# A change to a kernel

A Trainium2 kernel in raw Bass. Each change is traced through the code before it is run; then its result is given, and at the end why.

## The inputs

From the reference program:

~~~python
kernel_name = 'mk_seq_preln_d2_jaxref_r8_545c63'
~~~

The reference program's inputs, by name, type and shape:

~~~text
L0_attn_h_t: float32 [2, 1024, 128]
L0_attn_W_DQ: float32 [128, 32]
L0_attn_b_DQ: float32 [32]
L0_attn_W_UQ: float32 [32, 1024]
L0_attn_b_UQ: float32 [1024]
L0_attn_W_DKV: float32 [128, 32]
L0_attn_b_DKV: float32 [32]
L0_attn_W_UK: float32 [32, 1024]
L0_attn_b_UK: float32 [1024]
L0_attn_W_UV: float32 [32, 1024]
L0_attn_b_UV: float32 [1024]
L0_attn_W_QR: float32 [32, 256]
L0_attn_b_QR: float32 [256]
L0_attn_W_KR: float32 [128, 32]
L0_attn_b_KR: float32 [32]
L0_attn_W_O: float32 [1024, 128]
L0_attn_b_O: float32 [128]
L0_ffn_gate_w: float32 [8, 128]
L0_ffn_expert_gate: float32 [8, 352, 128]
L0_ffn_expert_up: float32 [8, 352, 128]
L0_ffn_expert_down: float32 [8, 128, 352]
L0_ffn_shared_gate: float32 [352, 128]
L0_ffn_shared_up: float32 [352, 128]
L0_ffn_shared_down: float32 [128, 352]
L1_attn_w_qkv: float32 [128, 384]
L1_attn_w_out: float32 [128, 128]
L1_ffn_Wr: float32 [128, 8]
L1_ffn_br: float32 [8]
L1_ffn_W1: float32 [8, 128, 128]
L1_ffn_b1: float32 [8, 128]
L1_ffn_W2: float32 [8, 128, 128]
L1_ffn_b2: float32 [8, 128]
~~~

## The kernel

This version passes the check below. Parts that the changes do not touch are left out, as marked.

~~~python
from contextlib import ExitStack
import numpy as np
import concourse.bass as bass
from concourse import mybir
ALU = mybir.AluOpType
ACT = mybir.ActivationFunctionType
AX_X = mybir.AxisListType.X
F32 = mybir.dt.float32
F32R = mybir.dt.float32r
BF16 = mybir.dt.bfloat16
I32 = mybir.dt.int32
P = 128
D = 128
B, S = 2, 1024
T = B * S
NT = T // P
TS = S // P
CH = 512
NCH = T // CH
TC = CH // P
# ... lines 21 to 27 left out
QH = S // CH
# ... lines 29 to 35 left out
TOPK = 2
NB = TS * TOPK + E0 - 1
# ... lines 38 to 45 left out
HG = 4
# ... lines 47 to 71 left out
def max_slots(u):
# ... lines 73 to 82 left out
    return [[p if p and p[0] < U0 else None for p in row] + [None] * (5 - len(row)) for row in slots]
# ... lines 84 to 94 left out
            parts = [((i0, 0, P), (i0 + 2, P, 3 * P)), ((i0 + 1, 0, 2 * P),), ((i0 + 3, 0, CH),)]
        else:
            parts = [((i, 0, CH),) for i in range(i0, i0 + TC)]
        tiles += [(r, c, p) for r in range(HG) for p in parts]
    return tiles
MX1 = [maxima1(u) for u in range(U1)]
MX1_FROM = [{(i0, c): [m[1] == c and m[2][0][0] // TC * TC == i0 for m in MX1[u]].index(True)
             for i0, c in ((TC, 1), (TC, 0), (0, 0))} for u in range(U1)]
MX1_END = [[sum(len(m[2]) for m in MX1[u][:s + 1]) for s in range(len(MX1[u]))] for u in range(U1)]
N_MX1, NMX1 = len(MX1[0]), MX1_END[0][-1]
MX1_SPLIT = [MX1_FROM[u][(0, 0) if half_of(u, 1) == 0 else (TC, 1)] for u in range(U1)]
def first_bank(s):
    if s < MX1_SPLIT[0]:
        return (6, 4, 5)[s % 3]
    return (0, 1, 6)[s % 3] if s < 32 else s % 2
BANK_BEFORE = [max([n for n in range(s) if first_bank(n) == first_bank(s)], default=None) for s in range(N_MX1)]
LAST_IN_CTX_BANK = max(s for s in range(N_MX1) if first_bank(s) == 6)
FIRST_AHEAD, SECOND_AHEAD = 18, 2
SPLIT1_STEP = (MX1_SPLIT[1] + HG - 1) // HG
def first_slot(u, place):
    if u:
        return MX1_SPLIT[u] + place + 2 * HG
    steps, rest = K1_SPLIT[0] * HG, (K1 - K1_SPLIT[0]) * HG
    if place < steps:
        return FIRST_AHEAD + (N_MX1 - FIRST_AHEAD) * place // steps
    return N_MX1 + SECOND_AHEAD + -(-(place - steps) * (N_MX1 - HG - SECOND_AHEAD) // rest)
NSTACK1 = 2 * (HG + 1)
STACK1_KEYS = {0: (1, 1, 0), 1: (1, 1, 2), 4: (2, 0, 0), 5: (2, 0, 2)}
FRONT_MIX, FRONT_STATS, FRONT_RSTD, FRONT_XN = ((28, 29), (33, 34)), (30, 35), ((31, 32), (36, 37)), (33, 38)
FRONT_TURN, FRONT_QKV = (33, 39), (34, 40)
FIRST_KEYS, FIRST_QUERIES, FIRST_MAX = 41, 43, 44
FIRST_KEY_COPIES = {41: (0, 1), 42: (2, 3)}
SECOND_TURN = {(0, 6, 1): 2, (1, 6, 0): 3}
# ... lines 128 to 134 stand in the diff
W_EXP1 = 3 * D + 1
OUT_TURN, OUT_MM = {(2, 0): 0, (2, 1): 1}, {(3, 1): 0, (4, 0): 1}
LAST_TURN, ROUTE_AT, CHOOSE_AT = {(6, 1): 0, (8, 0): 1}, (7, 0), (8, 1)
OUT_ADD_AT, ROUTE_DVE_AT = {3: 0, 4: 1}, 7
N_NORM = 2 * TC + 5 + 3 * NEWTON
class Steps:
    def __init__(self, sem):
        self.sem, self.n = sem, 0
    def mark(self, ins):
        ins.then_inc(self.sem, 1)
        self.n += 1
        return self.n
def build(nc, d, out):
    with ExitStack() as ctx:
        def sb(name, shape, dt=F32):
            return ctx.enter_context(nc.sbuf_tensor(name, shape, dt))
        def sem(name):
            return ctx.enter_context(nc.semaphore(name))
        ps = ctx.enter_context(nc.psum_tensor("ps", [P, 8, CH], F32))
        ps_wide, ps_pair, ps_ctx, ps_misc = ps[:, 0:4, :], ps[:, 4:6, :], ps[:, 6, :], ps[:, 7, :]
        MAX0_BANKS, TURN0_BANK, DEN_BANK, ST0_BANKS, CTX_BANK = (0, 1, 7), 2, 3, (4, 5), 6
        MAX1_BANKS, ST1_BANKS, TURN1_BANK = (0, 1), (2, 3, 4, 5), 7
        MAX0_BANKS_FIRST = (4, 5, 7)
        PREP_BANKS, VO_BANK, VO_BIAS_BANK, CKV_BANK, Z0_BANKS_FIRST = (0, 1), 6, 3, 1, (2, 3)
        XNT_BANKS, CQ_BANKS, KV_BANKS, TURN0_BANKS_FIRST = (4, 5, 0, 0), (6, 0, 6, 6), (7, 1, 2, 3), (4, 5, 2, 3)
        x = sb("x", [P, NT, D])
        xn = sb("xn", [P, NT, D])
        xs, ys = ([nc.dram_tensor(f"{n}{b}", (NQ * QUAD * P, D), F32, kind="Internal").ap() for b in range(B)]
                  for n in ("to_experts", "of_experts"))
        xnT = sb("xnT", [P, T])
        stats = sb("stats", [P, NT, 6])
        mv = sb("mv", [P, NT, 2])
        lnv = sb("lnv", [P, 5, NT])
# ... lines 168 to 195 left out
        key_stack1 = [stacks[:, i * HG * S:(i + 1) * HG * S].rearrange("p (r n) -> p r n", r=HG) for i in range(2)]
# ... lines 197 to 203 left out
        first_rows, last_rows = (xnT[:, i * S:(i + 1) * S].rearrange("p (t k n) -> p t k n", t=TC, k=TOPK) for i in range(2))
        moved_rows = xn[:, TS:NT, :].rearrange("p (t k) n -> p t k n", k=TOPK)
        gathered = [first_rows, moved_rows, first_rows, last_rows]
# ... lines 207 to 215 left out
        share = sb("share", [P, NT, TOPK])
# ... lines 217 to 223 left out
        slot_f = sb("slot_f", [P, TOPK, TS])
        slot_i = sb("slot_i", [P, B, TOPK, TS], I32)
        slot_n = sb("slot_n", [P, 3, TOPK, TS], I32)
# ... lines 227 to 248 left out
                    vo[:].rearrange("p c g n -> p (c g n)")]
        wr = sb("wr", [P, E1])
        br = sb("br", [1, E1])
        rt = wm[0:1, 3, 4 * D:4 * D + 6 * B * E1].rearrange("p (a b e) -> p a b e", a=6, b=B)
        rt64 = wm[0:1, 3, 0:2 * B * E1 * E1].rearrange("p (a b e j) -> p a b e j", a=2, b=B, e=E1)
        ecount = sb("ecount", [1, E1])
        idx_f = sb("idx_f", [1, B, 2])
        idx_i = sb("idx_i", [1, B, 2], I32)
        experts1 = wm[:, 0:E1, WCOLS - W_EXP1:WCOLS]
        chosen = wm[:, 4:4 + B * TOPK, 0:W_EXP1].rearrange("p (b k) n -> p b k n", b=B)
        half_b2 = wm[:, E0, 0:B * D].rearrange("p (b n) -> p b n", b=B)
        x_in = [sem(f"x_in{i}") for i in range(NCH)]
        w0_in, wm_in, w1_in, exp1_in, out_done = map(sem, ("w0_in", "wm_in", "w1_in", "exp1_in", "out_done"))
        proj_in, zmap_in, vo_in = map(sem, ("proj_in", "zmap_in", "vo_in"))
        consts = sem("consts")
        identr_ok, ones_ok, fixed = sem("identr_ok"), sem("ones_ok"), sem("fixed")
        rows_fixed = sem("rows_fixed")
        ln_stats, ln_aggr, ln_var, ln_root, ln_step, half_step, ln_xn, ln_turn, ln_xT = map(
            sem, ("ln_stats", "ln_aggr", "ln_var", "ln_root", "ln_step", "half_step", "ln_xn", "ln_turn", "ln_xT"))
        prep_mm, prep_done = sem("prep_mm"), sem("prep_done")
        cq_mm, cq_hi, cq_lo, kv_mm, kv_done, ckv_mm, ckv_done = map(
            sem, ("cq_mm", "cq_hi", "cq_lo", "kv_mm", "kv_done", "ckv_mm", "ckv_done"))
        cq_copied, ctx_T, rden_ok, pair_add, den_mm, bias_add = map(sem, ("rden_ok", "cq_copied", "ctx_T", "pair_add", "den_mm", "bias_add"))
        v_copied, ctx1_T, ctx1_turn = map(sem, ("v_copied", "ctx1_T", "ctx1_turn"))
        v_ones = sem("v_ones")
        z_mm, z_hi, z_lo, mx_neg_ok, mx_ok, mx1_ok = map(sem, ("z_mm", "z_hi", "z_lo", "mx_neg_ok", "mx_ok", "mx1_ok"))
        s_mm, max_done, m_split, m_turn, m_rows = map(sem, ("s_mm", "max_done", "m_split", "m_turn", "m_rows"))
        st_mm, exp_done, pv_mm, ctx_out = map(sem, ("st_mm", "exp_done", "pv_mm", "ctx_out"))
        o_mm, o_add = map(sem, ("o_mm", "o_add"))
        gate_mm, gate_step, gate_exp, gate_sub = map(sem, ("gate_mm", "gate_step", "gate_exp", "gate_sub"))
        chosen_in, count_mm, slot_ok, block_ok = map(sem, ("chosen_in", "count_mm", "slot_ok", "block_ok"))
        xs_zero, scattered = sem("xs_zero"), [sem(f"scattered{b}") for b in range(B)]
        x_load, y_store = ([sem(f"{n}{i}") for i in range(2)] for n in ("x_load", "y_store"))
# ... lines 282 to 288 stand in the diff
        w_early_ok, w_hi_ok, w_lo_ok = map(sem, ("w_early_ok", "w_hi_ok", "w_lo_ok"))
        norm_step, norm_xn, norm_turn, norm_xT = map(sem, ("norm_step", "norm_xn", "norm_turn", "norm_xT"))
        qkv_mm, qk_out, v_out = map(sem, ("qkv_mm", "qk_out", "v_out"))
        pool_rope_mul, pool_rope = map(sem, ("pool_rope_mul", "pool_rope"))
        staged, stack_turn, stacked = map(sem, ("staged", "stack_turn", "stacked"))
        keys_zero = [sem(f"keys_zero{i}") for i in range(2)]
        stage_fixed = sem("stage_fixed")
        s1_mm, max1_done, m1_split, m1_turn, m1_rows = map(
            sem, ("s1_mm", "max1_done", "m1_split", "m1_turn", "m1_rows"))
        st1_mm, masked1, exp1_done, pv1_mm, ctx1_out = map(sem, ("st1_mm", "masked1", "exp1_done", "pv1_mm", "ctx1_out"))
        o1_turn, o1_T, o1_mm, o1_add = map(sem, ("o1_turn", "o1_T", "o1_mm", "o1_add"))
        last_step, last_xn, last_turn, last_xT = map(sem, ("last_step", "last_xn", "last_turn", "last_xT"))
        rt_mm, rt_step, idx_ok, chosen_ok, b2_step, b2_add = map(
            sem, ("rt_mm", "rt_step", "idx_ok", "chosen_ok", "b2_step", "b2_add"))
        f_mm, gelu_done, y_mm, y_add = map(sem, ("f_mm", "gelu_done", "y_mm", "y_add"))
        N_CONST = 3
        def z_bank(u, k):
            return Z0_BANKS_FIRST[k % 2] if u == 0 or (u == 1 and k < 2) else TURN0_BANK
        def max_bank(u, n):
            return MAX0_BANKS_FIRST[n % 3] if u == 0 else MAX0_BANKS[((u - 1) * NMX0 + n) % 3]
        def turn_bank(u, k):
            return TURN0_BANKS_FIRST[k] if u == 0 else TURN0_BANK
        def pt0(k, i):
            return pt[:, HQ * (k % 2) + i, :]
        def sums(u, j):
            return pair_sum[j % 2 + (2 if u >= SUMS_MOVE else 0)]
        def half_rows(u, c):
            r0 = HP * DC * ((c + u) % 2)
            return slice(r0, r0 + HP * DC)
        def ctx_rows(pp, i):
            h, c = i // QH, i % QH
            g = HP * ((c + pp) % 2) + h
            return slice(DC * g, DC * (g + 1))
# ... lines 322 to 328 left out
        def key_piece(u, r, c):
            return first_stack[:, r, :] if u == c == 0 else key_stack1[u % 2][:, r, c * CH:(c + 1) * CH]
# ... lines 331 to 350 left out
        def _(sp):
# ... lines 352 to 358 left out
            for c in range(2, NCH):
# ... lines 360 to 372 left out
            def load(q):
                b, g = q // NQ, q % NQ
                if g == 0:
                    sp.wait_ge(scattered[b], 16 * TOPK * TS)
# ... lines 377 to 397 left out
            sp.wait_ge(ed_mm, NCH)
# ... lines 399 to 401 left out
            for c in range(NCH):
                sp.wait_ge(y_add, c + 1)
                sp.dma_start(od[c], x[:, c * TC:(c + 1) * TC, :]).then_inc(out_done, 16)
            sp.wait_ge(out_done, 16 * NCH)
        @block.gpsimd
        def _(pool):
# ... lines 408 to 431 left out
            for c in range(2, NCH):
# ... lines 433 to 471 left out
            pool.wait_ge(ln_turn, NCH)
            for u in range(U0):
                for j in range(NPAIR if u + 1 < U0 else 2):
                    if u + 1 < U0:
                        pair_adds(u, j)
                    elif j == 0:
                        early_low_weights()
                    if u and j == 1:
                        contexts_out(u - 1)
                    if j == 1 and u + 1 < U0:
                        low_max(u + 1)
                    if u == 0:
                        xc = x[:, j * TC:(j + 1) * TC, :]
                        nc.gpsimd.tensor_tensor(xc, xc, vo_bias[:].unsqueeze(1).broadcast_to([P, TC, D]),
                                                ALU.add).then_inc(bias_add, 1)
                    if u in (UH - 1, UH) and j < QH:
                        if j == 0:
                            pool.wait_ge(st_mm, u * TS * HQ)
                        copy_cq((u + 1) % 2, 1, j)
            def scatter(b):
                pool.wait_ge(slot_ok, b + 1)
                for k in range(TOPK):
                    for i in range(TS):
                        nc.gpsimd.indirect_dma_start(
                            xs[b], bass.IndirectOffsetOnAxis(ap=slot_i[:, b, k, i:i + 1], axis=0),
                            xn[:, b * TS + i, :], None).then_inc(scattered[b], 16)
            def gather(c, ts=range(TC)):
                b = c // QH
                if c % QH == 0:
                    for i in range(2):
                        pool.wait_ge(y_store[i], 16 * (b + 1) * NQ // 2)
                if c == 1:
                    pool.wait_ge(scattered[1], 16 * TOPK * TS)
                if c == 2:
                    pool.wait_ge(mix_add, TC * TOPK)
                if c == 3:
                    pool.wait_ge(eu_mm, 3 * NCH)
                for t in ts:
                    for k in range(TOPK):
                        i = c % QH * TC + t
# ... lines 512 to 518 stand in the diff
            scatter(1)
            pool.wait_ge(prep_mm, 4)
            pool.wait_ge(den_mm, U0 * NPAIR)
            nc.gpsimd.memset(v1[:, :, :, :, DH:DH + 1], 1.0).then_inc(v_ones, 1)
            gather(0)
            gather(1)
            none = zero[:].unsqueeze(2).unsqueeze(3).broadcast_to([P, TS, HG, DH])
            def stage_keys(u, pp):
                if u >= 2:
                    pool.wait_ge(stack_turn, u * 4 - 5)
                stage(u, 0, kstage[pp], big[:, 1], (0, 8, 16))
            def stage_queries(u, pp):
                if u >= 2:
                    pool.wait_ge(m1_turn, u * 2 - 2)
                stage(u, 1, qstage[pp], big[:, 0], (0, 16, 8))
            def stage(u, n, dst, src, cols, ts=slice(0, TS), done=None):
                done = (u + 1) * 8 + 4 * n if done is None else done
                val = src.rearrange("p t b n -> p t (b n)")[:, ts, u * HG * DH:(u + 1) * HG * DH]
                raw = rawqk[:, n, ts].rearrange("p t (h w) -> p t h w", w=DH)
                pool.wait_ge(staged, done)
                nc.gpsimd.tensor_copy(rawqk[:, n, ts], val).then_inc(staged, 1)
                hi_a, hi_b, lo = (dst[:, ts, :, c:c + DH] for c in cols)
                pool.wait_ge(staged, done + 1)
                zeros = none[:, ts]
                nc.gpsimd.tensor_tensor(hi_a, raw, zeros, ALU.add).then_inc(staged, 1)
                if n == 1:
                    nc.gpsimd.memset(dst[:, ts, :, 3 * DH:3 * DH + 2].bitcast(F32), 0.0)
                nc.gpsimd.tensor_tensor(hi_b, raw, zeros, ALU.add).then_inc(staged, 1)
                pool.wait_ge(staged, done + 2)
                nc.gpsimd.tensor_tensor(lo, raw, hi_a.bitcast(F32), ALU.subtract).then_inc(staged, 1)
            def first_stage(c, n):
                ts = slice(c * TC, (c + 1) * TC)
                if n == 0:
                    stage(0, 0, kstage[0], big[:, 1], (0, 8, 16), ts, 8 * c)
                else:
                    stage(0, 1, qstage[0], big[:, 0], (0, 16, 8), ts, 8 * c + 4)
            def stage_values(u, pp):
                if u >= 2:
                    pool.wait_ge(pv1_mm, u * K1 - K1)
                nc.gpsimd.tensor_copy(v_cur[pp].rearrange("p t h w -> p t (h w)"),
                                      v1.rearrange("p t b h w -> p t (b h w)")
                                      [:, :, u * HG * (DH + 1):(u + 1) * HG * (DH + 1)]).then_inc(v_copied, 1)
            def mask(u, k):
                if DIAG1[u][k]:
                    pool.wait_ge(exp1_done, u * (2 * K1) + (2 * k + 2))
                for o, w in DIAG1[u][k]:
# ... lines 565 to 570 stand in the diff
                for t in range(TC):
                    nc.gpsimd.tensor_scalar(xn[:, t, :], x[:, c * TC + t, :], mv[:, c % 2 * TC + t, 0:1],
                                            norm[:, c % 2, 3, t:t + 1], ALU.subtract, ALU.mult).then_inc(norm_xn, 1)
            def pool_ropes(c, n):
                a, done = 1 - n, 2 * c + n
                i0, b, h = c % 2 * TC, c // 2, DH // 2
                qk = big[:, a, i0:i0 + TC, b, :].rearrange("p t (h w) -> p t h w", w=DH)
                space = xnT[:, c % 2 * S:(c % 2 + 1) * S] if c >= QH else half[:, 2 * a * CH:2 * (a + 1) * CH]
                scratch = space.rearrange("p (k t h w) -> p k t h w", k=2, t=TC, w=DH)
                ta, tb = scratch[:, 0], scratch[:, 1]
                def over_heads(tab, lo, hi):
# ... lines 582 to 588 stand in the diff
                nc.gpsimd.tensor_tensor(tb[:, :, :, 0:h], qk[:, :, :, h:DH], over_heads(sin, 0, h), ALU.mult).then_inc(pool_rope_mul, 1)
                nc.gpsimd.tensor_tensor(tb[:, :, :, h:DH], qk[:, :, :, 0:h], over_heads(sin, h, DH), ALU.mult).then_inc(pool_rope_mul, 1)
                pool.wait_ge(pool_rope_mul, 3 * (done + 1))
                nc.gpsimd.tensor_tensor(qk, ta, tb, ALU.add).then_inc(pool_rope, 1)
                pool.wait_ge(pool_rope, done + 1)
            pool.wait_ge(consts, N_CONST)
            pool.wait_ge(xs_zero, 16 * B * (-(-NQ * QUAD * D // (TS * P))))
            nc.gpsimd.memset(kstage[0][:, :, :, 3 * DH:3 * DH + 2].bitcast(F32), 1.0).then_inc(stage_fixed, 1)
            pool.wait_ge(stage_fixed, 1)
            for n in range(2):
                pool_ropes(0, n)
                first_stage(0, n)
            pool.wait_ge(x_turn, Q_ALL)
            nc.gpsimd.memset(kstage[1][:].bitcast(F32), 0.0).then_inc(stage_fixed, 1)
            for n in range(2):
                pool_ropes(1, n)
                first_stage(1, n)
            pool.wait_ge(v_out, TS)
            pool.wait_ge(v_ones, 1)
            stage_values(0, 0)
            pool.wait_ge(bu_mm, N_ALL)
            nc.gpsimd.memset(qstage[1][:].bitcast(F32), 0.0).then_inc(stage_fixed, 1)
            pool.wait_ge(stage_fixed, 3)
            nc.gpsimd.memset(kstage[1][:, :, :, 3 * DH:3 * DH + 2].bitcast(F32), 1.0).then_inc(stage_fixed, 1)
            pool.wait_ge(stage_fixed, 4)
# ... lines 614 to 625 stand in the diff
                    gather(3, [k - 3])
# ... lines 627 to 632 stand in the diff
                if u + 2 < U1 and u != U1 // B - 2:
                    stage_keys(u + 2, u % 2)
                for k in range(K1_SPLIT[u]):
                    mask(u, k)
                    if u == U1 // B - 2 and k == 0:
                        pool_ropes(3, 0)
                if u == U1 // B - 2:
                    stage_keys(u + 2, u % 2)
                    pool_ropes(3, 1)
                if u + 2 < U1:
                    stage_queries(u + 2, u % 2)
                if u + 1 < U1:
                    stage_values(u + 1, 1 - u % 2)
                if u == 1:
                    second_xn(3)
                    for n in range(2):
                        pool_ropes(2, n)
                for k in range(K1_SPLIT[u], K1):
                    mask(u, k)
            for b in range(B):
                pool.wait_ge(chosen_ok, TOPK * (b + 1))
                b2 = [chosen[:, b, k, 2 * D + 1:W_EXP1] for k in range(TOPK)]
                nc.gpsimd.tensor_tensor(half_b2[:, b], b2[0], b2[1], ALU.add).then_inc(b2_step, 1)
                pool.wait_ge(b2_step, 2 * b + 1)
                nc.gpsimd.tensor_scalar(half_b2[:, b], half_b2[:, b], 0.5, None, ALU.mult).then_inc(b2_step, 1)
                pool.wait_ge(b2_step, 2 * b + 2)
                for c in range(b * QH, (b + 1) * QH):
                    pool.wait_ge(last_xn, (c + 1) * TC)
                    xc = x[:, c * TC:(c + 1) * TC, :]
                    nc.gpsimd.tensor_tensor(xc, xc, half_b2[:, b].unsqueeze(1).broadcast_to([P, TC, D]),
                                            ALU.add).then_inc(b2_add, 1)
        @block.scalar
        def _(act):
# ... lines 666 to 723 left out
            def second_xnT(c):
                act.wait_ge(ln_turn, NCH + c + 1)
# ... lines 726 to 849 left out
            for i in range(N_ALL):
# ... lines 851 to 868 left out
                for c in range(NCH // B):
# ... lines 870 to 897 left out
            def choose(b):
# ... lines 899 to 901 left out
                for k in range(TOPK):
                    e = act.value_load(idx_i[0:1, b, k:k + 1], min_val=0, max_val=E1 - 1)
                    copy(chosen[:, b, k, :], experts1[:, bass.ds(e, 1), :].rearrange("p o n -> p (o n)")).then_inc(chosen_ok, 1)
            def gelu(c, k):
                if k == 0:
                    act.wait_ge(chosen_ok, TOPK * (c // QH + 1))
                act.wait_ge(f_mm, 2 * c + k + 1)
                if c == NCH - 1 and k == 0:
# ... lines 910 to 912 left out
            def first_unit1():
                for k in range(K1):
                    for g in range(2):
                        exps1(0, k, g, True)
                        if k == g == 0:
                            act.wait_ge(keys_zero[1], 1)
# ... lines 919 to 941 left out
            def unit1(u, pp, s=True, t=True):
                for k in range(K1):
                    for g in range(2):
# ... lines 945 to 951 left out
                        elif k in STACK1_KEYS:
# ... lines 953 to 980 left out
            copy(key_stack1[0][:, :, CH:S], zero[:].unsqueeze(2).broadcast_to([P, HG, CH])).then_inc(half_zero, 1)
# ... lines 982 to 1009 left out
        def _(pe):
# ... lines 1011 to 1066 left out
            def turn_max(u, k):
# ... lines 1068 to 1073 left out
                elif u:
# ... lines 1075 to 1127 left out
            def gate_logits(b, c):
                pe.wait_ge(ln_xT, NCH + 2 * b + (2 if b else c + 1))
# ... lines 1130 to 1145 left out
            def unit0(u, pp):
# ... lines 1147 to 1153 left out
                for k in range(TS):
# ... lines 1155 to 1163 left out
                    elif u:
# ... lines 1165 to 1205 left out
            for n in range(NMX0):
# ... lines 1207 to 1230 left out
                if n == 20:
                    pe.wait_ge(kv_done, NCH)
# ... lines 1233 to 1240 left out
            pe.wait_ge(cq_lo, NCH)
# ... lines 1242 to 1261 left out
            def shared_up(c, fs=range(3)):
                for f in fs:
# ... lines 1264 to 1270 left out
                    for bank, w0, done in ((gate_bank(n), 0, eg_mm), (up_bank(n), F0, eu_mm)):
                        mm(ps[0:m, bank, :], wm[:, E0, w0 + f * P:w0 + f * P + m], xnT[:, c * CH:(c + 1) * CH],
                           start=True, stop=True).then_inc(done, 1)
            def shared_down(c, ts=range(TC)):
# ... lines 1275 to 1277 left out
                elif c == 2:
# ... lines 1279 to 1291 left out
            for c in range(2, NCH):
# ... lines 1293 to 1301 left out
            def front_turn(c):
                pe.wait_ge(norm_xn, c * TC + TC)
                if c == 0:
                    pe.wait_ge(moe_add, B + 1)
# ... lines 1306 to 1324 left out
            def turn_stack(u, pp, n, before):
# ... lines 1326 to 1328 left out
                elif n < 2:
# ... lines 1330 to 1336 left out
            def block_up(n):
# ... lines 1338 to 1343 left out
                for bank, w0, done in ((n % 2, 0, bg_mm), (2 + n % 2, F0, bu_mm)):
# ... lines 1345 to 1348 left out
                    mm(o, lo, whi, start=False, stop=True).then_inc(done, 1)
# ... lines 1350 to 1365 left out
            def scores_max1(u, pp, s):
# ... lines 1367 to 1369 left out
                if u == 0 and s == MX1_SPLIT[0]:
                    pe.wait_ge(stacked, NSTACK1)
                    pe.wait_ge(silu_done, 3 * NCH)
# ... lines 1373 to 1383 left out
                elif s >= 2:
                    pe.wait_ge(max1_done, u * NMX1 + MX1_END[u][s - 2])
                elif u:
# ... lines 1387 to 1397 left out
            for i in range(N_ALL):
# ... lines 1399 to 1403 left out
                if i == 0:
                    pe.wait_ge(moe_add, B)
# ... lines 1406 to 1422 left out
                for c in range(NCH // B):
# ... lines 1424 to 1437 left out
            def turn_max1(u, pp, n, before):
                pe.wait_ge(m1_split, u * 4 + (2 * n + 2))
# ... lines 1440 to 1494 left out
            def maxima_piece(u, pp, s, k, r):
                for n in range(first_slot(u, HG * k + r), first_slot(u, HG * k + r + 1)):
                    if n < N_MX1:
                        scores_max1(u, pp, n)
                    elif s:
# ... lines 1500 to 1526 left out
            def hidden(c, k):
                if k == 0:
                    pe.wait_ge(last_xT, c + 1 if c else QH)
                    pe.wait_ge(chosen_ok, TOPK * (c // QH + 1))
# ... lines 1531 to 1534 left out
            def expert_out(c, ts=range(TC)):
# ... lines 1536 to 1539 left out
                for t in ts:
                    for k in range(TOPK):
                        ins = mm(ps[:, Y_BANKS[c % 2], t * P:(t + 1) * P], gelu_pt(c, k)[:, t * P:(t + 1) * P],
                                 chosen[:, c // QH, k, D:2 * D], start=(k == 0), stop=(k == TOPK - 1))
# ... lines 1544 to 1581 left out
            def unit1(u, pp, s=True, t=True):
                for k in range(K1):
                    for r in range(HG):
# ... lines 1585 to 1590 left out
                        elif k == 0 and s:
# ... lines 1592 to 1660 left out
        def _(dve):
# ... lines 1662 to 1771 left out
            def add_output1(c):
                dve.wait_ge(o_mm, c + 1)
                if c == 0:
                    dve.wait_ge(bias_add, NCH)
                xc = x[:, c * TC:(c + 1) * TC, :].rearrange("p t n -> p (t n)")
                v.tensor_tensor(xc, ps[:, OUT_BANKS[c], :], xc, ALU.add).then_inc(o_add, 1)
# ... lines 1778 to 1921 left out
            def slots(b):
# ... lines 1923 to 1940 left out
                for k in range(TOPK):
# ... lines 1942 to 1946 left out
                row, block, quad = (slot_n[:, j] for j in range(3))
                n = gs.mark(v.tensor_copy(row, slot_f[:]))
                dve.wait_ge(gate_step, n)
                gs.mark(v.tensor_scalar(block, row, 7, None, ALU.logical_shift_right))
                n = gs.mark(v.tensor_scalar(quad, row, 9, None, ALU.logical_shift_right))
# ... lines 1952 to 1971 left out
            def shares(b):
                ts = slice(b * TS, (b + 1) * TS)
                for k in range(TOPK):
# ... lines 1975 to 1977 left out
                    n = gs.mark(v.tensor_reduce(share[:, ts, k], g8[:, 1, ts], AX_X, ALU.add))
                    dve.wait_ge(gate_step, n)
                n = gs.mark(v.tensor_reduce(g1[:, 1, ts], share[:, ts, :], AX_X, ALU.add))
# ... lines 1981 to 1985 left out
                gs.mark(v.tensor_tensor(share[:, ts, :], share[:, ts, :], over(g1[:, 3, ts], TOPK), ALU.mult))
# ... lines 1987 to 1991 left out
            def shared_add(c):
                dve.wait_ge(ed_mm, c + 1)
                xc = x[:, c * TC:(c + 1) * TC, :].rearrange("p t n -> p (t n)")
                v.tensor_tensor(xc, ps[:, DOWN_BANKS[c], :], xc, ALU.add).then_inc(moe_add, 1)
            dve.wait_ge(w0_in, 16 * W0_LOADS)
            probabilities(0)
            probabilities_normed(0)
            ranks(0, 0)
            last_sums(2)
            ranks(0, 1)
            slots(0)
            last_sums(3)
            block_experts(0)
            last_context(U0 - 1)
            shared_hidden(0, 0)
            shared_hidden(0, 1)
            for n, e in enumerate(LATE_EXPERTS):
                dve.wait_ge(w_hi_ok, n + 1)
                low_weights(e)
            for c in range(2, NCH):
                add_output1(c)
                second_stats(c * TC, (c + 1) * TC)
                shared_hidden(0 if c == 2 else 1, 2 if c == 2 else 0)
            half_var(1, 1)
            quick_estimate(1)
            shared_hidden(1, 1)
            quick_newton(1)
            shared_hidden(1, 2)
            quick_newton(1)
            quick_newton(1)
            dve.wait_ge(half_step, hs.n)
            norm_chunk(2)
            norm_chunk(3)
            shared_add(0)
            shared_add(1)
            probabilities(1)
# ... lines 2028 to 2034 stand in the diff
                    dve.wait_ge(mix_add, c * TC * TOPK + t + 1)
                xc = x[:, c * TC + t, :]
                v.scalar_tensor_tensor(out=xc, in0=gathered[c][:, t, k, :], scalar=share[:, c * TC + t, k:k + 1],
                                       in1=xc, op0=ALU.mult, op1=ALU.add).then_inc(mix_add, 1)
            def norm_op(c, n):
                i, n0, t0 = c % 2, c * N_NORM, c % 2 * TC
# ... lines 2041 to 2047 stand in the diff
                    v.bn_stats(stats[:, t0 + n, :], x[:, c * TC + n, :]).then_inc(norm_step, 1)
                elif n == TC:
                    v.tensor_copy(tmp, stats[:, t0:t0 + TC, 0]).then_inc(norm_step, 1)
                elif n < m:
                    t = t0 + n - TC - 1
                    v.bn_aggr(mv[:, t, :], stats[:, t, :]).then_inc(norm_step, 1)
                elif n == m:
                    v.tensor_scalar(var, mv[:, t0:t0 + TC, 1], EPS, None, ALU.add).then_inc(norm_step, 1)
                elif n == m + 1:
                    v.tensor_scalar(neg, var, -0.5, None, ALU.mult).then_inc(norm_step, 1)
                elif n == m + 2:
                    v.tensor_scalar(bits, var.bitcast(I32), 1, None, ALU.logical_shift_right).then_inc(norm_step, 1)
                elif n == m + 3:
                    v.tensor_scalar(r.bitcast(I32), bits, -1.0, float(0x5F3759DF), ALU.mult, ALU.add).then_inc(norm_step, 1)
                elif (n - m - 4) % 3 == 0:
                    v.tensor_tensor(tmp, r, r, ALU.mult).then_inc(norm_step, 1)
                elif (n - m - 4) % 3 == 1:
                    v.tensor_tensor(tmp, tmp, neg, ALU.mult).then_inc(norm_step, 1)
                else:
                    v.scalar_tensor_tensor(out=r, in0=tmp, scalar=1.5, in1=r, op0=ALU.add, op1=ALU.mult).then_inc(norm_step, 1)
            def front_mix(c, k):
                for t in range(TC):
                    mix(c, k, t)
            def front_stats(c):
                for n in range(2 * TC + 1):
                    norm_op(c, n)
            def front_rstd(c, part):
                middle = N_NORM - 2 * NEWTON
# ... lines 2076 to 2085 stand in the diff
                    dve.wait_ge(scattered[0], 16 * TOPK * TS)
                else:
                    dve.wait_ge(norm_turn, c)
                for t in range(TC):
                    v.tensor_scalar(xn[:, t, :], x[:, c * TC + t, :], mv[:, c * TC + t, 0:1], norm[:, c, 3, t:t + 1],
                                    ALU.subtract, ALU.mult).then_inc(norm_xn, 1)
            def front_qkv(t):
                bank = ps[:, FRONT_BANKS[1], :]
                dve.wait_ge(qkv_mm, TC + t + 1)
                v.tensor_copy(v1[:, TC + t, 0, :, 0:DH], bank[:, 2 * D:3 * D].rearrange("p (h w) -> p h w", w=DH)).then_inc(v_out, 1)
                v.tensor_copy(big[:, :, TC + t, 0, :], bank[:, 0:2 * D].rearrange("p (k n) -> p k n", k=2)).then_inc(qk_out, 1)
            def first_keys(r):
                dve.wait_ge(stack_turn, 1)
                rows = slice(RS * r, RS * (r + 1))
                v.tensor_copy(first_stack[rows, r, :], ps[rows, TURN1_BANK, :]).then_inc(stacked, 1)
            def first_queries():
                dve.wait_ge(stack_turn, 2)
                v.tensor_copy(first_stack[:, HG, :], ps[:, TURN1_BANK, :]).then_inc(stacked, 1)
            def block_x_lo(q):
                dve.wait_ge(xs_hi_ok, q + 1)
                w = QUADS[q % NQ] * P
                v.tensor_tensor(xs_lo[q % 2][:, 0:w], ps[:, XT_BANK, 0:w], xs_hi[q % 2][:, 0:w].bitcast(F32),
                                ALU.subtract).then_inc(xs_lo_ok, 1)
            def block_hidden(n):
                dve.wait_ge(bsilu, n + 1)
                dve.wait_ge(bu_mm, n + 1)
                v.tensor_tensor(pt[:, 2 + n % 2, 0:F0], ps[:, 2 + n % 2, 0:F0], pt[:, n % 2, 0:F0],
                                ALU.mult).then_inc(bh_done, 1)
            block_x_lo(0)
            probabilities_normed(1)
            block_hidden(0)
            for i in range(N_ALL):
                if i not in SHARED_AT:
# ... lines 2119 to 2140 left out
                for c in range(NCH // B):
# ... lines 2142 to 2165 left out
                    dst = (mx if i < TC else mx_part)[pp][:, n:n + 1]
                    tile = ps[:, max1_bank(u, s), o:o + w]
                    if c == i // TC:
                        v.tensor_tensor_reduce(tile, tile, later[:, CH - w:CH], 1.0, NEG, ALU.add, ALU.max,
                                               dst).then_inc(max1_done, 1)
                    else:
                        v.tensor_reduce(dst, tile, AX_X, ALU.max).then_inc(max1_done, 1)
            def split_max1(u, pp, n):
                dve.wait_ge(max1_done, u * NMX1 + (NMX1 if n else MX1_END[u][MX1_SPLIT[u] - 1]))
                t0 = half_of(u, n) * TC
                if t0:
                    part = mx_part[pp][:].rearrange("p (r t c) -> p r t c", r=HG, c=2)
                    v.tensor_tensor(mx[pp][:].rearrange("p (r t) -> p r t", r=HG)[:, :, TC:TS], part[:, :, :, 0],
                                    part[:, :, :, 1], ALU.max).then_inc(mx1_ok, 1)
                    dve.wait_ge(mx1_ok, u + 1)
                m = mx[pp][:].rearrange("p (r t) -> p t r", r=HG)[:, t0:t0 + TC, :]
                hi, lo = (qstage[pp][:, t0:t0 + TC, :, 3 * DH + i] for i in range(2))
                v.tensor_scalar(hi, m, -1.0, None, ALU.mult).then_inc(m1_split, 1)
                dve.wait_ge(m1_split, u * 4 + (2 * n + 1))
                v.scalar_tensor_tensor(out=lo, in0=m, scalar=-1.0, in1=hi.bitcast(F32), op0=ALU.mult,
                                       op1=ALU.subtract).then_inc(m1_split, 1)
            def contexts_out1(u, n):
                c = half_of(u, n)
                dve.wait_ge(ctx1_turn, u * 2 + (n + 1))
                a = ps[:, TURN1_BANK, :].rearrange("p (t r n) -> p t r n", t=TC, r=HG)
                r = rden[:].rearrange("p (t r) -> p t r", r=HG)
                v.reciprocal(r, a[:, :, :, DH]).then_inc(ctx1_out, 1)
                dve.wait_ge(ctx1_out, u * 4 + (2 * n + 1))
                dst = ao.rearrange("p t b n -> p t (b n)")[:, c * TC:(c + 1) * TC, bass.ds(u * (HG * DH), HG * DH)] \
                    .rearrange("p t (r w) -> p t r w", w=DH)
                v.tensor_tensor(dst, a[:, :, :, 0:DH], r.unsqueeze(3).broadcast_to([P, TC, HG, DH]),
                                ALU.mult).then_inc(ctx1_out, 1)
            def second_front_at(u, place):
# ... lines 2199 to 2205 stand in the diff
                    for r in range(HG):
                        for n in range(first_slot(u, HG * k + r), first_slot(u, HG * k + r + 1)):
                            if u == 0 and n == N_MX1:
                                split_max1(u, pp, 1)
                            if n < N_MX1:
                                maximum1(u, pp, n)
                            elif s:
                                maximum1(u + 1, 1 - pp, n - N_MX1)
                        second_front_at(u, HG * k + r)
                    if u and k == 0:
                        split_max1(u, pp, 1)
                    if k == (SPLIT1_STEP if u else K1 - 2) and s:
                        split_max1(u + 1, 1 - pp, 0)
                    if k == 2 and u:
                        contexts_out1(u - 1, 1)
                    if k == K1 - 2:
                        contexts_out1(u, 0)
                    if u == U1 - 1 and k in OUT_ADD_AT:
                        add_output2(OUT_ADD_AT[k])
                        last_norm(OUT_ADD_AT[k])
                    if u == U1 - 1 and k == ROUTE_DVE_AT:
                        route1(0)
            ls, rs = Steps(last_step), Steps(rt_step)
            def add_output2(c):
                dve.wait_ge(o1_mm, c + 1)
                xc = x[:, c * TC:(c + 1) * TC, :].rearrange("p t n -> p (t n)")
                v.tensor_tensor(xc, ps[:, OUT1_BANKS[c], :], xc, ALU.add).then_inc(o1_add, 1)
                dve.wait_ge(o1_add, c + 1)
                for t in range(c * TC, (c + 1) * TC):
                    n = ls.mark(v.bn_stats(stats[:, t, :], x[:, t, :]))
                dve.wait_ge(last_step, n)
                for t in range(c * TC, (c + 1) * TC):
                    ls.mark(v.bn_aggr(mv[:, t, :], stats[:, t, :]))
# ... lines 2239 to 2259 left out
            def route1(b):
                s_r, rank, pick = rt[:, 0, b, :], rt[:, 1, b, :], [rt[:, 2 + k, b, :] for k in range(TOPK)]
# ... lines 2262 to 2275 left out
                for k in range(TOPK):
# ... lines 2277 to 2279 left out
                for k in range(TOPK):
# ... lines 2281 to 2283 left out
            def add_expert(c):
                dve.wait_ge(b2_add, c + 1)
                dve.wait_ge(y_mm, c + 1)
                xc = x[:, c * TC:(c + 1) * TC, :].rearrange("p t n -> p (t n)")
                v.scalar_tensor_tensor(out=xc, in0=ps[:, Y_BANKS[c % 2], :], scalar=0.5, in1=xc,
# ... lines 2289 to 2369 left out
~~~

## The check

Each version is built for the chip and then run in the instruction-level simulator with its race detector on. The run must end, and the outputs must be finite and agree with the reference within bounds. A version can fail by a data race, a semaphore race, a deadlock, NaN or inf, wrong values, a read of memory that it has not written, or a refusal by the build. The simulator fills memory that was never written with NaN and refuses most reads of bytes that still belong to an earlier tile. The race detector takes semaphore waits and drains, with what follows from them, as order. Queue order serves between TensorE's matmuls and transposes, except in the row-tile case below; on another engine it does not order a compute instruction's write after an earlier compute instruction's read, whatever the distance. It also counts as data races, when nothing orders them, two engines on one PSUM bank and 32-partition quadrant, reads included; two matmuls from different row tiles of one tiling mode into one bank and quadrant; and two Pool instructions in which different Q7 cores both read or both write the same 16 partitions, the cores being counted from each operand's start partition. A wait on an engine's compute instruction covers its earlier compute instructions. Most reads of SBUF or PSUM bytes last written under another tensor's name are refused, padding included.

## Change 1, to the kernel above

~~~diff
--- before.py
+++ after.py
@@ -128,7 +128,7 @@
 SECOND_QKV = {(0, 7, 1): (2, 0), (0, 8, 0): (2, 1), (0, 9, 1): (2, 2), (1, 1, 1): (2, 3),
               (1, 6, 1): (3, 0), (1, 7, 1): (3, 1), (1, 8, 0): (3, 2), (1, 9, 1): (3, 3)}
 SHARED_AT = {NB - 1: 2, N_ALL - 1: 3}
-SECOND_FRONT = {2: (14, 3), 3: (33, 2)}
+SECOND_FRONT = {2: (14, 3), 3: (37, 2)}
 EARLY_EXPERTS, LATE_EXPERTS = (0, 3, 6, 7), (1, 2, 4, 5)
 RANKS_AT, COUNTS_AT, SLOTS_AT, EXPERTS_AT, SHARES_AT = (0, 1), 2, 3, 4, (5, 6)
 NEWTON = 3
@@ -282,7 +282,8 @@
         x_turn, xs_hi_ok, xs_lo_ok = map(sem, ("x_turn", "xs_hi_ok", "xs_lo_ok"))
         bg_mm, bu_mm, bsilu, bh_done, bh_turn, bh_T, by_mm, by_ok = map(
             sem, ("bg_mm", "bu_mm", "bsilu", "bh_done", "bh_turn", "bh_T", "by_mm", "by_ok"))
-        gathered_in, mix_add = [sem(f"gathered{c}") for c in range(NCH)], sem("mix_add")
+        gathered_in, mix_add, second_add = [sem(f"gathered{c}") for c in range(NCH)], sem("mix_add"), sem("second_add")
+        second_half_in = sem("second_half_in")
         eg_mm, eu_mm, silu_done, h_done, ed_mm, moe_add = map(
             sem, ("eg_mm", "eu_mm", "silu_done", "h_done", "ed_mm", "moe_add"))
         first_zero, half_zero = sem("first_zero"), sem("half_zero")
@@ -512,7 +513,7 @@
                         nc.gpsimd.indirect_dma_start(
                             gathered[c][:, t, k, :], None, ys[b],
                             bass.IndirectOffsetOnAxis(ap=slot_i[:, b, k, i:i + 1], axis=0),
-                            ).then_inc(gathered_in[c], 16)
+                            ).then_inc(second_half_in if c == 2 and t >= 2 else gathered_in[c], 16)
             pool.wait_ge(xs_zero, 16 * B * (-(-NQ * QUAD * D // (TS * P))))
             scatter(0)
             nc.gpsimd.memset(first_stack[:, 0:HG, :].bitcast(F32), 0.0).then_inc(first_zero, 1)
@@ -565,6 +566,23 @@
                     block = pt[:, 4 * (k % 2):4 * (k % 2) + HG, o:o + P]
                     nc.gpsimd.affine_select(block, block, [[0, HG], [1, P]], ALU.is_ge, 0.0, base=0,
                                             channel_multiplier=-1).then_inc(masked1, 1)
+            def second_mix(c, ts=range(TC)):
+                pool.wait_ge(second_half_in if c == 2 and ts[0] else gathered_in[c], 16 * len(ts) * TOPK)
+                pool.wait_ge(moe_add, NCH)
+                done, n = (c - QH) * 3 * TC, len(ts) * TOPK
+                done += ts[0] * 3
+                for t in ts:
+                    for k in range(TOPK):
+                        row = gathered[c][:, t, k, :]
+                        nc.gpsimd.tensor_scalar(row, row, share[:, c * TC + t, k:k + 1], None, ALU.mult).then_inc(second_add, 1)
+                pool.wait_ge(second_add, done + n)
+                for k in range(TOPK):
+                    if k:
+                        pool.wait_ge(second_add, done + n + k * len(ts) // 2)
+                    for h in range(len(ts) // 2):
+                        t = ts[0] + 2 * h
+                        xc = x[:, c * TC + t:c * TC + t + 2, :]
+                        nc.gpsimd.tensor_tensor(xc, xc, gathered[c][:, t:t + 2, k, :], ALU.add).then_inc(second_add, 1)
             def second_xn(c):
                 pool.wait_ge(norm_step, (c + 1) * N_NORM)
                 pool.wait_ge(norm_turn, c)
@@ -582,7 +600,7 @@
                     return tab[:, i0:i0 + TC, lo:hi].unsqueeze(2).broadcast_to([P, TC, H1, hi - lo])
                 pool.wait_ge(qk_out, c * TC + TC)
                 if c >= QH:
-                    pool.wait_ge(mix_add, (c + 1) * TC * TOPK)
+                    pool.wait_ge(second_add, (c - 1) * TC * 3)
                 else:
                     pool.wait_ge(w1_in, 16 * W1_LOADS)
                 nc.gpsimd.tensor_tensor(ta, qk, over_heads(cos, 0, DH), ALU.mult).then_inc(pool_rope_mul, 1)
@@ -614,12 +632,16 @@
             stage_keys(1, 1)
             stage_queries(1, 1)
             stage_values(1, 1)
+            pool.wait_ge(m1_split, 2)
             nc.gpsimd.memset(key_stack1[1].rearrange("p r n -> p (r n)").bitcast(F32), 0.0).then_inc(keys_zero[1], 1)
-            nc.gpsimd.memset(key_stack1[0][:, :, 0:CH].bitcast(F32), 0.0).then_inc(keys_zero[0], 1)
+            gather(2, range(2))
             for k in range(7):
                 mask(0, k)
-                if k < 3:
-                    gather(2, [(0,), (1,), (2, 3)][k])
+                if k == 3:
+                    nc.gpsimd.memset(key_stack1[0][:, :, 0:CH].bitcast(F32), 0.0).then_inc(keys_zero[0], 1)
+                if 1 <= k < 3:
+                    gather(2, [k + 1])
+                    second_mix(2, range(2 * k - 2, 2 * k))
                 if k == 3:
                     stage_keys(2, 0)
                 if k >= 3:
@@ -627,6 +649,7 @@
                 if k == 5:
                     second_xn(2)
             stage_queries(2, 0)
+            second_mix(3)
             for k in range(7, K1):
                 mask(0, k)
             for u in range(1, U1):
@@ -2028,7 +2051,7 @@
             def mix(c, k, t):
                 if k == 0 and t == 0:
                     dve.wait_ge(gathered_in[c], 16 * TC * TOPK)
-                    dve.wait_ge(moe_add, NCH if c >= 2 else B)
+                    dve.wait_ge(moe_add, B)
                     if c == 0:
                         dve.wait_ge(gate_step, gs.n)
                 if k:
@@ -2041,7 +2064,7 @@
                 var, neg, tmp, r = (norm[:, i, k, :] for k in range(4))
                 bits, m = norm_bits[:, i, :], 2 * TC + 1
                 if n == 0:
-                    dve.wait_ge(mix_add, (c + 1) * TC * TOPK)
+                    dve.wait_ge(*((second_add, (c - 1) * TC * 3) if c >= QH else (mix_add, (c + 1) * TC * TOPK)))
                 if n == TC or n == m or n > m and n != m + 2:
                     dve.wait_ge(norm_step, n0 + n)
                 if n < TC:
@@ -2076,10 +2099,8 @@
                 for n in range(middle, N_NORM) if part else range(2 * TC + 1, middle):
                     norm_op(c, n)
             def second_front(c, n):
-                if n < TOPK * TC:
-                    mix(c, n // TC, n % TC)
-                elif n < TOPK * TC + N_NORM:
-                    norm_op(c, n - TOPK * TC)
+                if n < N_NORM:
+                    norm_op(c, n)
             def front_xn(c):
                 dve.wait_ge(norm_step, c * N_NORM + N_NORM)
                 if c == 0:
@@ -2199,7 +2220,7 @@
                 for c, (first, n) in SECOND_FRONT.items():
                     for m in range(n):
                         at = (u * HG * K1 + place - first) * n + m
-                        if 0 <= at < TOPK * TC + N_NORM:
+                        if 0 <= at < N_NORM:
                             second_front(c, at)
             def unit1(u, pp, s):
                 for k in range(K1):
~~~

### Trace

**Step 1. The hunks in order.**
- `SECOND_FRONT[3]`: first place 33 becomes 37, still two ops per place.
- New semaphores `second_add` and `second_half_in`.
- `gather`: chunk 2 rows with t >= 2 increment `second_half_in` instead of `gathered_in[2]`.
- New Pool function `second_mix`: reads `gathered[c]` and `share`, writes `gathered[c]` and `x`, increments `second_add`.
- `pool_ropes`, c >= QH: waits `second_add` (c-1)*12 instead of `mix_add`.
- Pool's unit 0: added wait `m1_split` 2; `keys_zero[0]` memset moved to k == 3; `gather(2, range(2))` before the loop; gathers of t=2,3 and two half mixes at k=1,2; `second_mix(3)` after `stage_queries(2, 0)`.
- DVE `mix`: the `moe_add` wait is B only.
- `norm_op` n == 0: waits `second_add` for c >= 2.
- `second_front` and its place loop: only N_NORM ops.

**Step 2. Counts of `second_add`.** TC = 4, TOPK = 2. A half mix has n = 4 multiplies, then one two-tile add for each k, 6 in all. The first half has done = 0: waits 4, then 4+0+1*2//2 = 5 before the k=1 add; end 6. The second half has done = 0+2*3 = 6: waits 10, then 11; end 12. Chunk 3 has done = (3-2)*12 = 12, n = 8: wait 20, adds to 22, wait 20+4//2 = 22, end 24. Consumers ask for (c-1)*12, which is 12 for chunk 2 and 24 for chunk 3. The totals agree, and only Pool increments this semaphore.

**Step 3. Can different DMA increments meet a gather wait?** `gather(2, range(2))` issues t=0,1 with k=0,1: four DMAs, 64 on `gathered_in[2]`. The first half waits 16*2*2 = 64, the full total. `gather(2, [k + 1])` gives t=2 at k=1 and t=3 at k=2, so `second_half_in` totals 64. `second_mix(2, range(2, 4))` has `ts[0]` = 2 and waits for that total after both issues. With one shared semaphore, t=2 could have helped fill the first 64; the separate name excludes this. Chunk 3 gathers one t at each of k=3..6, eight DMAs, 128, and its mix waits 128.

**Step 4. Does Pool read `share` before it is written?** `second_mix` has no `gate_step` wait. `gather(2, ...)` executes `pool.wait_ge(mix_add, TC * TOPK)` first. Those eight increments come from DVE chunk 0 mixes, the first of which runs after `dve.wait_ge(gate_step, gs.n)`. The mark count there covers the marked share steps built by then. The block loop lines that place `shares(1)` are left out, but the former chunk 2 and 3 mixes had no other gate wait either. The order passes from gate_step through mix_add to Pool.

**Step 5. Race on `x` chunks 2 and 3?** Earlier DVE writes are `add_output1` and `shared_add`; Pool waits `moe_add` NCH = 4, which covers them and the earlier DVE instructions. The two adds to one pair of tiles are separated by the wait on 5, 11 or 22. DVE's `bn_stats` waits 12 or 24. `second_xn` reads `x` after `norm_step` 66 or 88, itself behind those waits. Later `add_output2` on DVE is behind `norm_op`'s `second_add` wait. Nothing is open.

**Step 6. Race on the gathered rows?** Each in-place multiply follows its DMA wait; each add follows the multiplies' wait, as Pool instructions need. The early `gather(2)` writes the `xnT` half used by `first_rows`. It was formerly behind `mask(0, 0)`. Could earlier readers still be active? Chunk 0's mixes are covered by `mix_add` 8. If PE read a transposed chunk there for QKV, Pool has already waited `qk_out` 8 through `pool_ropes(1, n)` and `v_out` TS. The new `m1_split` wait adds more DVE coverage. `pool_ropes(2, n)` and `(3, n)` overwrite the halves after 12 and 24. The buffer of the chunk 2 transposes is in left-out lines; its producers still come after `norm_xn`, hence after `second_add`.

**Step 7. Can the `m1_split` 2 wait block the machine?** Its two increments are in `split_max1(0, 0, 0)`, which needs unit 0's first-half maxima. ACT waits `keys_zero[1]` in `first_unit1` only after `exps1(0, 0, 0, True)`, whose shift must follow this split. Pool's later memset is therefore not needed for the split, as far as the printed lines show.

**Step 8. `keys_zero[0]` moved.** It is issued at k == 3, before `stage_keys(2, 0)`. Any copy of unit 2's keys needs that staging anyway, so Pool's order supplies the zero first. It would hang only if an unseen waiter stood before the exps of k=3.

**Step 9. DVE waits against Pool's loop.** Chunk 2 starts at place 14, k=3, r=2. Pool must have passed `mask(0, 2)`, needing at most `exp1_done` 6. The previous version had the same need, since it waited for every chunk 2 gather there. N_NORM = 8+5+9 = 22; at three per place the ops end at place 21, and `second_xn(2)` comes at k == 5. Chunk 3 starts at place 37, k=9, r=1. Pool must have passed `mask(0, 6)`, `second_xn(2)` and `stage_queries(2, 0)`, the latter waiting `m1_turn` 2, which requires split n=1 at slot `N_MX1`. `first_slot` puts that slot just past place K1_SPLIT[0]*HG. K1_SPLIT is left out; Pool keeps the same stage before `mask(0, 7)`. Chunk 3 takes 11 places, 37 to 47, after chunk 2, so `norm_step` keeps its order.

**Step 10. Removed DVE mixes.** Their waits were `gathered_in`, `moe_add` and `mix_add`; Pool now holds the first two. `norm_op` writing `stats`, `mv` and `norm` over older reads: n == TC waits `norm_step` 48 on chunk 2's own later `bn_stats`, covering earlier DVE reads, before `mv` and `tmp` are rewritten. `stats` readers of chunk 0 were covered by its wait at m. `mix_add` now ends at 16; both printed waits above that were replaced.

**Step 11. Legality.** Pool's operands are all SBUF, F32, starting at partition 0, with shapes [P, D] and [P, 2, D]; the [P, 1] scalar form matches `second_xn`. The listed semaphores number about 150, of the 256 on the core, of which some are reserved.

**Step 12. Weighing.** No fault was found. The riskiest new access is Pool's read-modify-write of `x` and `gathered[2]` by halves; `second_half_in` and `pool.wait_ge(moe_add, NCH)` close it. The remaining doubt is a hang through left-out schedule lines. A pass is expected.

Verdict before the run: it passes the check (chance of passing: 83 in 100).

### Result

The version passed the check. It also gave the right result on a Trainium2 chip.

## Why change 1 passed

A near version failed with a semaphore race:

~~~text
SemaphoreRace: Pool (I-793) waits for semaphore $190 gathered2 >= 64, which can be met by Pool (I-768) (incremented it to 16), Pool (I-771) (incremented it to 32), Pool (I-774) (incremented it to 48), Pool (I-777) (incremented it to 64) and also by Pool (I-774) (incremented it to 48), Pool (I-777) (incremented it to 64), Pool (I-788) (incremented it to 80), Pool (I-791) (incremented it to 96): on hardware the wait may pass after either.
~~~

From that version to this one:

~~~diff
--- before.py
+++ after.py
@@ -284,4 +284,5 @@
             sem, ("bg_mm", "bu_mm", "bsilu", "bh_done", "bh_turn", "bh_T", "by_mm", "by_ok"))
         gathered_in, mix_add, second_add = [sem(f"gathered{c}") for c in range(NCH)], sem("mix_add"), sem("second_add")
+        second_half_in = sem("second_half_in")
         eg_mm, eu_mm, silu_done, h_done, ed_mm, moe_add = map(
             sem, ("eg_mm", "eu_mm", "silu_done", "h_done", "ed_mm", "moe_add"))
@@ -513,5 +514,5 @@
                             gathered[c][:, t, k, :], None, ys[b],
                             bass.IndirectOffsetOnAxis(ap=slot_i[:, b, k, i:i + 1], axis=0),
-                            ).then_inc(gathered_in[c], 16)
+                            ).then_inc(second_half_in if c == 2 and t >= 2 else gathered_in[c], 16)
             pool.wait_ge(xs_zero, 16 * B * (-(-NQ * QUAD * D // (TS * P))))
             scatter(0)
@@ -567,5 +568,5 @@
                                             channel_multiplier=-1).then_inc(masked1, 1)
             def second_mix(c, ts=range(TC)):
-                pool.wait_ge(gathered_in[c], 16 * (ts[-1] + 1) * TOPK)
+                pool.wait_ge(second_half_in if c == 2 and ts[0] else gathered_in[c], 16 * len(ts) * TOPK)
                 pool.wait_ge(moe_add, NCH)
                 done, n = (c - QH) * 3 * TC, len(ts) * TOPK
~~~

The place most likely to break is the first half mix of chunk 2. `gather(2, range(2))` issues four DMAs, 64 in all. At k = 1, `gather(2, [k + 1])` issues two more before `second_mix(2, range(0, 2))` waits for 64.

In the near version all of these incremented `gathered_in[2]`. The message shows the consequence: the wait for `gathered2 >= 64` can be met by I-768 to I-777, or with I-788 and I-791, the t = 2 gathers, counted in. The Trainium skill's page "DMA: Bandwidth & Descriptors" gives the chip-side rule. The 16 engines finish independently, so a later DMA's early completions can fill an earlier one's count. Rows of t = 0 or 1 could then be multiplied before they land.

Here `second_half_in if c == 2 and t >= 2 else gathered_in[c]` splits the count. `gathered_in[2]` ends at 64 and the first half waits for 64. `second_half_in` reaches 64 only after t = 2 and t = 3, both issued before the second half waits for `16 * len(ts) * TOPK` = 64. Each wait therefore asks for everything issued on its semaphore. Chunk 3 keeps one semaphore safely: eight DMAs, one wait for 128.

The trace in hindsight. Step 3 decided it, and names the failure of the near version: "t=2 could have helped fill the first 64".

Step 9 has one false detail: slot `N_MX1` is "just past place K1_SPLIT[0]*HG". `first_slot(0, steps)` is `N_MX1 + 2`, so the loop of the place before it, K1_SPLIT[0]*HG - 1, already contains `N_MX1`. The conclusion is unharmed.

Steps 4, 6, 7, 8 and 9 leaned on left-out lines: where `shares(1)` runs, who else reads the `xnT` half, the `keys_zero` waiters and `K1_SPLIT`. The pass settles that those orders hold in the simulator and that nothing hangs; the chip run gave the right result.

To carry over. When a gather is split so that part of it is consumed while later DMAs are already issued, check that each wait asks for the full total issued so far on its semaphore; otherwise the later part needs its own semaphore, unless its increments are ordered after those that the wait counts.
